# A change to a kernel

A Trainium2 kernel in raw Bass. Each change is traced through the code before it is run; then its result is given, and at the end why.

## The inputs

From the reference program:

~~~python
kernel_name = 'mk_dlrm_tower_d1_rec_r8_a50d77'
~~~

The reference program's inputs, by name, type and shape:

~~~text
dense_ctx: float32 [2048, 16]
ids: int32 [2048, 32]
tbl_0: float32 [125000, 64]
tbl_1: float32 [12500, 64]
tbl_2: float32 [1250, 64]
tbl_3: float32 [12500, 64]
tbl_4: float32 [1000, 64]
tbl_5: float32 [125000, 64]
tbl_6: float32 [12500, 64]
tbl_7: float32 [1000, 64]
tbl_8: float32 [1000, 64]
tbl_9: float32 [1250, 64]
tbl_10: float32 [1250, 64]
tbl_11: float32 [125000, 64]
tbl_12: float32 [1250, 64]
tbl_13: float32 [12500, 64]
tbl_14: float32 [1000, 64]
tbl_15: float32 [1250, 64]
tbl_16: float32 [1000, 64]
tbl_17: float32 [12500, 64]
tbl_18: float32 [1250, 64]
tbl_19: float32 [12500, 64]
tbl_20: float32 [1000, 64]
tbl_21: float32 [12500, 64]
tbl_22: float32 [12500, 64]
tbl_23: float32 [1250, 64]
tbl_24: float32 [1000, 64]
tbl_25: float32 [1250, 64]
tbl_26: float32 [1000, 64]
tbl_27: float32 [1250, 64]
tbl_28: float32 [1000, 64]
tbl_29: float32 [1000, 64]
tbl_30: float32 [1000, 64]
tbl_31: float32 [1000, 64]
W_top1: float32 [512, 512]
b_top1: float32 [512]
W_top2: float32 [512, 256]
b_top2: float32 [256]
W_top3: float32 [256, 1]
L0_rec_W: float32 [496, 64, 64]
~~~

## The kernel

This version passes the check below.

~~~python
from contextlib import ExitStack
import numpy as np
import concourse.bass as bass
from concourse import mybir
F32 = mybir.dt.float32
U32 = mybir.dt.uint32
ALU = mybir.AluOpType
ACT = mybir.ActivationFunctionType
AXIS = mybir.AxisListType
P = 128
BATCH = 2048
F = 32
D = 64
PAIRS = F // 2
BANK = 512
H1, H2 = 512, 256
WIDE = [128, 384, 512, 512, 512]
BLOCKS = len(WIDE)
FROM = [sum(WIDE[:t]) for t in range(BLOCKS)]
SUBS = [n // P for n in WIDE]
KEPT = 4
KEPT_COLS = KEPT * P
SEGS = 2 * 2 * KEPT
ACT_SEGS = 10
CROSSES = [(PAIRS - KEPT) * s for s in SUBS]
NEAR, GROUP = [], []
for n in range(1, PAIRS):
    more = [(m, n) for m in (range(n) if n < KEPT else range(KEPT, n))]
    if n == PAIRS - 1 or n % 4 == 1 and n > 1:
        more.append((None, 3 if n == PAIRS - 1 else n // 4 - 1))
    NEAR += more
    GROUP += [n] * len(more)
NEARS = len(NEAR)
OWN_AT = [NEAR.index((None, g)) for g in range(4)]
STEPS = [NEARS + c for c in CROSSES]
START = [sum(STEPS[:t]) for t in range(BLOCKS + 1)]
CSTART = [sum(CROSSES[:t]) for t in range(BLOCKS + 1)]
CROSS_COL, NEAR_COL, CHUNK_COL = {}, [], []
col = 0
for n in range(1, PAIRS):
    CHUNK_COL.append(col)
    if n >= KEPT:
        CROSS_COL[n] = col
        col += KEPT_COLS
    for p in range(NEARS):
        if GROUP[p] == n:
            NEAR_COL.append(col)
            col += P
CHUNK_COL.append(col)
RING = 3
PSLOTS = 8
CSLOTS = 3
RAWS = 4
ROUNDS = NEARS // 2
BURST = 4
BURSTS = NEARS // BURST
CHUNK_ROUNDS = [16, 16, 6]
SUMMED = len(CHUNK_ROUNDS)
CHUNKS = SUMMED + 1
CHUNK_END = [sum(CHUNK_ROUNDS[:c + 1]) for c in range(SUMMED)]
CROSS_ROW = 12
DENSE_ROWS = 28
MLPS = H1 // P + H2 // P + 1
HALVES = [(o, h) for o in range(MLPS) for h in range(1 if o == MLPS - 1 else 2)]
def chunk_of(r):
    c = next(c for c in range(SUMMED) if r < CHUNK_END[c])
    return c, r - (CHUNK_END[c] - CHUNK_ROUNDS[c])
def schedule():
    order, turns, halves, cross, waiting = [], {}, {}, {}, 0
    reduce = (64 * (SEGS - ACT_SEGS) + 150) / 960
    pool, pe, dve, act = 4.0, 0.0, 0.0, 0.0
    turned, landed, left_done, acc_done = [], [], [], []
    def land(g):
        nonlocal pool
        t, n = divmod(g, PAIRS)
        if n >= KEPT:
            r = t * (PAIRS - KEPT) + n - KEPT - RAWS
            if r >= 0:
                pool = max(pool, turned[r // (PAIRS - KEPT) * PAIRS + KEPT + r % (PAIRS - KEPT)])
        pool += 2.5 * SUBS[t]
        landed.append(pool + 2.5)
    def turn(where):
        nonlocal pe, act
        g = len(turned)
        turns.setdefault(where, []).append(g)
        pe = max(pe, landed[g]) + 0.25 + 0.46 * WIDE[g // PAIRS] / BANK
        act = max(act, pe) + 0.2 + WIDE[g // PAIRS] / 1200
        turned.append(pe)
        if g + 1 < BLOCKS * PAIRS:
            land(g + 1)
    land(0)
    for t in range(BLOCKS):
        here = []
        order.append(here)
        near, far, todo = 0, 0, list(HALVES) if t else []
        crossed = t == 0
        last, since = {}, -9
        def flush(where):
            nonlocal pe
            if todo and todo[0][1] == 1:
                halves.setdefault(where, []).append(todo.pop(0))
                pe += 1.706 * WIDE[t - 1] / BANK + 0.2
        def may_turn():
            g = len(turned)
            if g >= BLOCKS * PAIRS or todo and todo[0][1] == 1:
                return False
            if g // PAIRS == t:
                return pe > landed[g] + 3
            n = g % PAIRS
            free = near > OWN_AT[0] if n < KEPT else near == NEARS or near > NEAR.index((n, PAIRS - 1)) \
                if n < PAIRS - 1 else False
            return g // PAIRS == t + 1 and free and (n < KEPT or far >= (n - KEPT + 1) * SUBS[t]) \
                and len(here) > last.get(n, 0) + 3 and pe > landed[g] + 3
        for i in range(STEPS[t]):
            ready = len(turned) - t * PAIRS
            can_near = near < NEARS and ready > GROUP[near]
            can_far = far < CROSSES[t] and ready > KEPT + far // SUBS[t]
            due = far * (NEARS - 7) < (near - 7) * CROSSES[t]
            while not (can_near or can_far) or not can_near and near < NEARS \
                    and (near < 7 or pe > landed[len(turned)] + 1):
                flush((t, i, 0))
                turn((t, i, 1))
                ready += 1
                can_near = near < NEARS and ready > GROUP[near]
                can_far = far < CROSSES[t] and ready > KEPT + far // SUBS[t]
            since += 1
            if since == 3 and crossed and todo:
                halves.setdefault((t, i, 2), []).append(todo.pop(0))
                pe += 1.706 * WIDE[t - 1] / BANK + 0.4
            u = len(left_done)
            if u >= RING:
                pe = max(pe, left_done[u - RING])
            if can_near and not (can_far and due):
                here.append(near)
                if NEAR[near][0] is None:
                    for n in range(4 * NEAR[near][1], 4 * NEAR[near][1] + 4):
                        last[n] = i
                else:
                    last[NEAR[near][0]] = last[NEAR[near][1]] = i
                near += 1
                pe += 0.853 * WIDE[t] / BANK
                dve = max(dve, pe + 0.2) + (2 * WIDE[t] + 150) / 960
            else:
                here.append(NEARS + far)
                last[KEPT + far // SUBS[t]] = i
                far += 1
                pe += 0.853
                k = len(acc_done)
                if waiting == CSLOTS:
                    dve += waiting * reduce
                    waiting = 0
                if k >= CSLOTS:
                    dve = max(dve, acc_done[k - CSLOTS])
                dve = max(dve, pe + 0.2) + 1.22
                act = max(act, dve + 0.1) + 0.25 * ACT_SEGS
                acc_done.append(act)
                left_done.append(dve)
                waiting += 1
            if here[-1] < NEARS:
                left_done.append(dve)
            if here[-1] >= NEARS or near % BURST:
                continue
            b = near // BURST - 1
            since = 0
            dve += waiting * reduce
            waiting = 0
            if may_turn():
                turn((t, i, 3))
            pe += 1.706 * WIDE[t if b else max(t - 1, 0)] / BANK + 0.38
            if not crossed:
                cross[t, i, 4] = True
                crossed = True
                pe += 0.7
            elif may_turn():
                turn((t, i, 4))
        assert not todo, (t, todo)
    return order, turns, halves, cross
ORDER, TURN_AT, HALF_AT, CROSS_AT = schedule()
NEAR_DONE = [[START[t] + ORDER[t].index(p) + 1 for p in range(NEARS)] for t in range(BLOCKS)]
FAR_DONE = [[START[t] + ORDER[t].index(NEARS + k) + 1 for k in range(CROSSES[t])] for t in range(BLOCKS)]
USED = [[max([NEAR_DONE[t][p] for p in range(NEARS)
              if NEAR[p][0] is None and NEAR[p][1] == n // 4 or NEAR[p][0] is not None and n in NEAR[p]]
             + [FAR_DONE[t][k] for k in range(CROSSES[t]) if KEPT + k // SUBS[t] == n])
         for n in range(PAIRS)] for t in range(BLOCKS)]
PLACES = [(t, i, w) for t in range(BLOCKS) for i in range(STEPS[t]) for w in range(5)]
X, MLP, FOURTH = range(3)
SIDE = []
for place in PLACES:
    SIDE += [(MLP, (place[0] - 1) * MLPS + o + 1) for o, h in HALF_AT.get(place, []) if h == 0]
    SIDE += [(X, g + 1) for g in TURN_AT.get(place, [])]
    SIDE += [(FOURTH, place[0])] if place in CROSS_AT else []
SIDE.append((FOURTH, BLOCKS))
def far_of(t, k):
    return KEPT + k // SUBS[t], k % SUBS[t]
def dlrm_kernel(nc, ids, tables, w_pairs, dense_t, w_top1, b_top1, w_top2, b_top2, w_top3,
                ident_in, sel_in, out):
    ctx = ExitStack()
    with ctx:
        def sb(name, cols, dt=F32):
            return ctx.enter_context(nc.sbuf_tensor(name, [P, cols], dt))
        def ps(name, cols):
            return ctx.enter_context(nc.psum_tensor(name, [P, cols], F32))
        def sem(name):
            return ctx.enter_context(nc.semaphore(name))
        w = sb("w", CHUNK_COL[-1])
        x = sb("x", PAIRS * BANK)
        kept = [sb(f"kept{v}", BANK // P * KEPT_COLS) for v in range(2)]
        raw = sb("raw", RAWS * BANK)
        mixed = sb("mixed", 2 * BANK)
        prods = sb("prods", PSLOTS * 2 * BANK)
        cprods = sb("cprods", CSLOTS * 2 * BANK)
        cz = sb("cz", 2 * BANK)
        z = [sb(f"z{c}", (2 if c < 2 else 1) * BANK) for c in range(CHUNKS)]
        w1 = sb("w1", CHUNKS * H1)
        w2 = sb("w2", (H1 // P) * H2)
        w3 = sb("w3", H2 // P)
        b1 = sb("b1", H1 // P)
        b2 = sb("b2", H2 // P)
        h1 = sb("h1", (H1 // P) * BANK)
        ident = sb("ident", P)
        sel = sb("sel", 62)
        idx = sb("idx", BATCH // P * F, U32)
        left = ps("left", RING * 2 * BANK)
        z_sum = ps("z_sum", BANK)
        side = ps("side", BANK)
        idx_in = [sem(f"idx_in{v}") for v in range(2)]
        consts_in = sem("consts_in")
        w_in = [sem(f"w_in{n}") for n in range(1, PAIRS)]
        top_in = sem("top_in")
        dense_in = sem("dense_in")
        kept_in = [[sem(f"kept_in{v}{n}") for n in range(KEPT)] for v in range(2)]
        gathered = [sem(f"gathered{s}") for s in range(RAWS)]
        slot_free = sem("slot_free")
        x_turned = sem("x_turned")
        x_ready = sem("x_ready")
        mixed_in = sem("mixed_in")
        left_ready = sem("left_ready")
        prods_ready = sem("prods_ready")
        prods_summed = sem("prods_summed")
        cz_clear = sem("cz_clear")
        act_summed = sem("act_summed")
        dve_summed = sem("dve_summed")
        fourth_turned = sem("fourth_turned")
        fourth_ready = sem("fourth_ready")
        z_ready = sem("z_ready")
        mlp_out = sem("mlp_out")
        mlp_taken = sem("mlp_taken")
        y_out = sem("y_out")
        low, high = slice(0, D), slice(D, P)
        def x_pair(t, k, rows=slice(0, P)):
            return x[rows, k * BANK:k * BANK + WIDE[t]]
        def left_bank(u, a, wide, rows=slice(0, P)):
            c = (u % RING * 2 + a) * BANK
            return left[rows, c:c + wide]
        def left_both(u, wide):
            c = u % RING * 2 * BANK
            return left[:, c:c + 2 * BANK].rearrange("p (a n) -> p a n", a=2)[:, :, 0:wide]
        def prods_both(q, wide):
            c = q % PSLOTS * 2 * BANK
            return prods[:, c:c + 2 * wide].rearrange("p (a n) -> p a n", a=2)
        def cprods_segs(k, first, last):
            c = k % CSLOTS * 2 * BANK
            return cprods[:, c + first * D:c + last * D]
        def cz_col(t, k):
            n, s = far_of(t, k)
            return s * P + 32 * (n - KEPT) + CROSS_ROW if n < 8 else BANK + s * P + SEGS * (n - 8)
        def raw_number(g):
            t, n = divmod(g, PAIRS)
            return t * (PAIRS - KEPT) + n - KEPT
        def raw_pair(r):
            return r // (PAIRS - KEPT) * PAIRS + KEPT + r % (PAIRS - KEPT)
        def rows_in(g):
            t, n = divmod(g, PAIRS)
            if n < KEPT:
                return sum(2 * SUBS[v] * 16 for v in range(t % 2, t + 1, 2))
            r = raw_number(g)
            return sum(2 * SUBS[k // (PAIRS - KEPT)] * 16 for k in range(r % RAWS, r + 1, RAWS))
        def z_chunk(t, c, rows=slice(0, P)):
            v = t % 2 * BANK if c < 2 else 0
            return z[c][rows, v:v + WIDE[t]]
        def h2(t, j):
            return z_chunk(t, j)
        def y(t):
            return h1[0:1, 0:WIDE[t]]
        def tail_bank(j):
            return left_bank(START[-1] - 3 + j // 2, j % 2, WIDE[-1])
        block = ctx.enter_context(nc.Block())
        @block.sync
        def _(sp):
            early = SUBS[0] * F
            def mix(t, g):
                sp.wait_ge(x_ready, t * PAIRS + 4 * g + 4)
                if t or g:
                    sp.wait_ge(prods_ready, NEAR_DONE[t if g else t - 1][OWN_AT[g - 1]])
                for rows, a, k, of in ((low, 0, 0, high), (high, 0, 1, low), (high, 1, 2, high), (low, 1, 3, low)):
                    sp.dma_start(mixed[rows, a * BANK:a * BANK + WIDE[t]],
                                 x_pair(t, 4 * g + k, of)).then_inc(mixed_in, 16)
            def dense(t):
                if t >= 1:
                    sp.wait_ge(mlp_out, (t - 1) * MLPS + H1 // P)
                for g in range(4):
                    p = 32 * g + DENSE_ROWS
                    sp.dma_start(z_chunk(t, 2, slice(p, p + 4)),
                                 dense_t[4 * g:4 * g + 4, FROM[t]:FROM[t] + WIDE[t]]).then_inc(dense_in, 16)
            def result(t):
                sp.wait_ge(mlp_taken, t * MLPS + MLPS)
                sp.dma_start(out[:, FROM[t]:FROM[t] + WIDE[t]], y(t)).then_inc(y_out, 16)
            sp.dma_start(idx[:, 0:early], ids[:, 0:early]).then_inc(idx_in[0], 16)
            for n in range(1, PAIRS):
                c = slice(CHUNK_COL[n - 1], CHUNK_COL[n])
                if n >= 4:
                    sp.wait_ge(x_turned, n - 3)
                sp.dma_start(w[:, c], w_pairs[:, c]).then_inc(w_in[n - 1], 16)
                if n == 4:
                    sp.dma_start(idx[:, early:], ids[:, early:]).then_inc(idx_in[1], 16)
                if n in (8, 11, 15):
                    mix(0, (8, 11, 15).index(n))
            sp.dma_start(w1[:, :].rearrange("p (c n) -> p c n", c=CHUNKS),
                         w_top1.rearrange("(c p) n -> p c n", p=P)).then_inc(top_in, 16)
            sp.dma_start(w2[:, :].rearrange("p (c n) -> p c n", c=H1 // P),
                         w_top2.rearrange("(c p) n -> p c n", p=P)).then_inc(top_in, 16)
            sp.dma_start(w3[:, :], w_top3).then_inc(top_in, 16)
            sp.dma_start(b1[:, :], b_top1).then_inc(top_in, 16)
            sp.dma_start(b2[:, :], b_top2).then_inc(top_in, 16)
            dense(0)
            mix(0, 3)
            for t in range(1, BLOCKS):
                mix(t, 0)
                mix(t, 1)
                dense(t)
                mix(t, 2)
                mix(t, 3)
                result(t - 1)
            result(BLOCKS - 1)
            sp.wait_ge(y_out, 16 * BLOCKS)
        @block.gpsimd
        def _(pool):
            for t in range(BLOCKS):
                if t < 2:
                    pool.wait_ge(idx_in[t], 16)
                for n in range(PAIRS):
                    r = raw_number(t * PAIRS + n)
                    if n == 0 and t >= 2:
                        pool.wait_ge(prods_ready, FAR_DONE[t - 2][-1])
                    elif n >= KEPT and r >= RAWS:
                        pool.wait_ge(x_turned, raw_pair(r - RAWS) + 1)
                    pool.sem_inc(slot_free, 1)
                    for h in range(2):
                        for s in range(SUBS[t]):
                            i = (FROM[t] // P + s) * F + 2 * n + h
                            if n < KEPT:
                                c = s * KEPT_COLS + n * P + h * D
                                rows, landed = kept[t % 2][:, c:c + D], kept_in[t % 2][n]
                            else:
                                c = r % RAWS * BANK + s * P + h * D
                                rows, landed = raw[:, c:c + D], gathered[r % RAWS]
                            pool.indirect_dma_start(
                                rows, None, tables[2 * n + h],
                                bass.IndirectOffsetOnAxis(ap=idx[:, i:i + 1], axis=0),
                            ).then_inc(landed, 16)
        @block.tensor
        def _(pe):
            sides = 0
            def side_free():
                nonlocal sides
                if sides:
                    what, count = SIDE[sides - 1]
                    if what == X:
                        pe.wait_ge(x_ready, count)
                    elif what == MLP:
                        pe.wait_ge(mlp_taken, count)
                    else:
                        pe.wait_ge(fourth_ready, count)
                sides += 1
            def turn(g):
                t, n = divmod(g, PAIRS)
                if n < KEPT:
                    pe.wait_ge(kept_in[t % 2][n], rows_in(g))
                else:
                    pe.wait_ge(gathered[raw_number(g) % RAWS], rows_in(g))
                side_free()
                for s in range(SUBS[t]):
                    if n < KEPT:
                        c = s * KEPT_COLS + n * P
                        rows = kept[t % 2][:, c:c + P]
                    else:
                        c = raw_number(g) % RAWS * BANK + s * P
                        rows = raw[:, c:c + P]
                    last = nc.tensor.transpose(side[:, s * P:(s + 1) * P], rows, ident[:, :])
                last.then_inc(x_turned, 1)
            def near(t, p):
                (m, n), c, wide, u = NEAR[p], NEAR_COL[p], WIDE[t], NEAR_DONE[t][p] - 1
                if p == 0 or GROUP[p] > GROUP[p - 1]:
                    if t == 0:
                        pe.wait_ge(w_in[GROUP[p] - 1], 16)
                    pe.wait_ge(x_ready, t * PAIRS + GROUP[p])
                if u >= RING:
                    pe.wait_ge(prods_ready, u - RING + 1)
                if m is None:
                    pe.wait_ge(x_ready, t * PAIRS + 4 * n + 4)
                    nc.tensor.matmul(left_bank(u, 0, wide, low), w[low, c:c + D],
                                     x_pair(t, 4 * n, low), start=True, stop=True)
                    nc.tensor.matmul(left_bank(u, 0, wide, high), w[high, c + D:c + P],
                                     x_pair(t, 4 * n + 1, high), start=True, stop=True)
                    nc.tensor.matmul(left_bank(u, 1, wide, high), w[low, c + D:c + P],
                                     x_pair(t, 4 * n + 2, low), start=True, stop=True)
                    nc.tensor.matmul(left_bank(u, 1, wide, low), w[high, c:c + D],
                                     x_pair(t, 4 * n + 3, high), start=True, stop=True).then_inc(left_ready, 1)
                    return
                nc.tensor.matmul(left_bank(u, 0, wide), w[low, c:c + P], x_pair(t, m, low), start=True, stop=True)
                nc.tensor.matmul(left_bank(u, 1, wide), w[high, c:c + P], x_pair(t, m, high),
                                 start=True, stop=True).then_inc(left_ready, 1)
            def cross(t, k):
                (n, s), u = far_of(t, k), FAR_DONE[t][k] - 1
                c = CROSS_COL[n]
                if s == 0:
                    if t == 0:
                        pe.wait_ge(w_in[n - 1], 16)
                    pe.wait_ge(x_ready, t * PAIRS + n + 1)
                if u >= RING:
                    pe.wait_ge(prods_ready, u - RING + 1)
                cols = slice(n * BANK + s * P, n * BANK + (s + 1) * P)
                nc.tensor.matmul(left_bank(u, 0, BANK), x[low, cols], w[low, c:c + KEPT_COLS], start=True, stop=True)
                nc.tensor.matmul(left_bank(u, 1, BANK), x[high, cols], w[high, c:c + KEPT_COLS],
                                 start=True, stop=True).then_inc(left_ready, 1)
            def reduce(t, r):
                c, s = chunk_of(r)
                if s == 0 and t * SUMMED + c >= 1:
                    pe.wait_ge(z_ready, t * SUMMED + c)
                if c == 2 and s == 0:
                    pe.wait_ge(act_summed, CSTART[t] + (8 - KEPT) * SUBS[t])
                    pe.wait_ge(dve_summed, CSTART[t] + (8 - KEPT) * SUBS[t])
                    for v in range(SUBS[t]):
                        cols = slice(v * P, (v + 1) * P)
                        nc.tensor.matmul(z_sum[:, cols], cz[:, cols], ident[:, :], start=(v == 0), stop=False)
                pe.wait_ge(prods_ready, NEAR_DONE[t][2 * r + 1])
                for g in range(4):
                    moving = prods_both(t * NEARS + 2 * r + g // 2, WIDE[t])[:, g % 2, :]
                    last = nc.tensor.matmul(z_sum[32 * g:32 * g + 32, 0:WIDE[t]],
                                            sel[:, 30 - 2 * s:62 - 2 * s], moving,
                                            start=(s == 0 and c < 2), stop=(s == CHUNK_ROUNDS[c] - 1))
                last.then_inc(prods_summed, 1)
            def fourth(t):
                side_free()
                pe.wait_ge(act_summed, CSTART[t + 1])
                pe.wait_ge(dve_summed, CSTART[t + 1])
                for v in range(SUBS[t]):
                    last = nc.tensor.transpose(side[:, v * P:(v + 1) * P],
                                               cz[:, BANK + v * P:BANK + (v + 1) * P], ident[:, :])
                last.then_inc(fourth_turned, 1)
            def layer1(t, j, c, bank):
                if j == 0:
                    if c == 0 and t == 0:
                        pe.wait_ge(top_in, 16 * 5)
                    if c < SUMMED:
                        pe.wait_ge(z_ready, t * SUMMED + c + 1)
                    else:
                        pe.wait_ge(fourth_ready, t + 1)
                    if c == 2:
                        pe.wait_ge(dense_in, (t + 1) * 4 * 16)
                return nc.tensor.matmul(bank, w1[:, c * H1 + j * P:c * H1 + (j + 1) * P], z_chunk(t, c),
                                        start=(c == 0), stop=(c == CHUNKS - 1))
            def layer2(t, j, c, bank):
                return nc.tensor.matmul(bank, w2[:, c * H2 + j * P:c * H2 + (j + 1) * P],
                                        h1[:, c * BANK:c * BANK + WIDE[t]],
                                        start=(c == 0), stop=(c == H1 // P - 1))
            def layer3(t, c, bank):
                return nc.tensor.matmul(bank[0:1, :], w3[:, c:c + 1], h2(t, c),
                                        start=(c == 0), stop=(c == H2 // P - 1))
            def top(t, o, half):
                bank = side[:, 0:WIDE[t]]
                if half == 0:
                    side_free()
                    if o >= 1:
                        pe.wait_ge(mlp_taken, t * MLPS + o)
                for c in (2 * half, 2 * half + 1):
                    if o < H1 // P:
                        last = layer1(t, o, c, bank)
                    elif o < MLPS - 1:
                        last = layer2(t, o - H1 // P, c, bank)
                    else:
                        last = layer3(t, c, bank)
                if half == 1 or o == MLPS - 1:
                    last.then_inc(mlp_out, 1)
            def finish(t):
                for j in range(H1 // P):
                    if j % 2 == 0:
                        pe.wait_ge(prods_ready, START[-1] - 2 + j // 2)
                    for c in range(2):
                        layer1(t, j, c, tail_bank(j))
                for r in range(ROUNDS - BURST // 2, ROUNDS):
                    reduce(t, r)
                fourth(t)
                for c in range(2, CHUNKS):
                    for j in range(H1 // P):
                        last = layer1(t, j, c, tail_bank(j))
                        if c == CHUNKS - 1:
                            last.then_inc(mlp_out, 1)
                for j in range(H2 // P):
                    for c in range(H1 // P):
                        pe.wait_ge(mlp_taken, t * MLPS + c + 1)
                        last = layer2(t, j, c, tail_bank(4 + j))
                    last.then_inc(mlp_out, 1)
                for c in range(H2 // P):
                    pe.wait_ge(mlp_taken, t * MLPS + H1 // P + c + 1)
                    last = layer3(t, c, side[:, 0:WIDE[t]])
                last.then_inc(mlp_out, 1)
            def serve(place):
                for o, half in HALF_AT.get(place, []):
                    top(place[0] - 1, o, half)
                for g in TURN_AT.get(place, []):
                    turn(g)
                if place in CROSS_AT:
                    fourth(place[0] - 1)
            pe.wait_ge(consts_in, 32)
            for t in range(BLOCKS):
                for i, k in enumerate(ORDER[t]):
                    for place in range(3):
                        serve((t, i, place))
                    if k >= NEARS:
                        cross(t, k - NEARS)
                        continue
                    near(t, k)
                    if k % BURST != BURST - 1:
                        continue
                    serve((t, i, 3))
                    b = k // BURST
                    for r in range(2 * b - 2, 2 * b):
                        if r >= 0:
                            reduce(t, r)
                        elif t >= 1:
                            reduce(t - 1, r + ROUNDS)
                    serve((t, i, 4))
            finish(BLOCKS - 1)
        @block.scalar
        def _(act):
            later = []
            def take_x(g):
                t, n = divmod(g, PAIRS)
                act.wait_ge(x_turned, g + 1)
                if t >= 1:
                    act.wait_ge(prods_ready, USED[t - 1][n])
                nc.scalar.copy(x_pair(t, n), side[:, 0:WIDE[t]]).then_inc(x_ready, 1)
            def sum_cross(t, k):
                n, s = far_of(t, k)
                if t == 0 and k == 0:
                    act.wait_ge(cz_clear, 1)
                if t >= 1 and s == 0 and n == KEPT:
                    act.wait_ge(prods_summed, (t - 1) * ROUNDS + CHUNK_END[1] + 1)
                if t >= 1 and s == 0 and n == 8:
                    act.wait_ge(fourth_turned, t)
                act.wait_ge(prods_ready, FAR_DONE[t][k])
                for e in range(ACT_SEGS):
                    c = cz_col(t, k) + e
                    one = cprods_segs(CSTART[t] + k, e, e + 1)
                    last = nc.scalar.activation(one, one, ACT.Copy, accum_out=cz[:, c:c + 1])
                last.then_inc(act_summed, 1)
            def take_z(t, c):
                act.wait_ge(prods_summed, t * ROUNDS + CHUNK_END[c])
                if c < 2 and t >= 2:
                    act.wait_ge(mlp_out, (t - 1) * MLPS)
                if c == 2 and t >= 1:
                    act.wait_ge(mlp_out, (t - 1) * MLPS + H1 // P)
                if c < 2:
                    last = nc.scalar.copy(z_chunk(t, c), z_sum[:, 0:WIDE[t]])
                else:
                    for g in range(4):
                        rows = slice(32 * g, 32 * g + DENSE_ROWS)
                        last = nc.scalar.copy(z_chunk(t, c, rows), z_sum[rows, 0:WIDE[t]])
                last.then_inc(z_ready, 1)
            def take_fourth(t):
                act.wait_ge(fourth_turned, t + 1)
                if t >= 1:
                    act.wait_ge(mlp_out, (t - 1) * MLPS + H1 // P)
                nc.scalar.copy(z_chunk(t, CHUNKS - 1), side[:, 0:WIDE[t]]).then_inc(fourth_ready, 1)
            def take_mlp(t, o, bank):
                act.wait_ge(mlp_out, t * MLPS + o + 1)
                if o < H1 // P:
                    if o == 0 and t >= 1:
                        act.wait_ge(y_out, t * 16)
                    nc.scalar.activation(h1[:, o * BANK:o * BANK + WIDE[t]], bank, ACT.Relu, bias=b1[:, o:o + 1])\
                        .then_inc(mlp_taken, 1)
                elif o < MLPS - 1:
                    j = o - H1 // P
                    nc.scalar.activation(h2(t, j), bank, ACT.Relu, bias=b2[:, j:j + 1])\
                        .then_inc(mlp_taken, 1)
                else:
                    nc.scalar.copy(y(t), bank[0:1, :]).then_inc(mlp_taken, 1)
            def serve(place):
                for o, half in HALF_AT.get(place, []):
                    if half == 1 or o == MLPS - 1:
                        take_mlp(place[0] - 1, o, side[:, 0:WIDE[place[0] - 1]])
                for g in TURN_AT.get(place, []):
                    take_x(g)
                if place in CROSS_AT:
                    take_fourth(place[0] - 1)
            act.dma_start(ident[:, :], ident_in).then_inc(consts_in, 16)
            act.dma_start(sel[:, :], sel_in).then_inc(consts_in, 16)
            for t in range(BLOCKS):
                for i, k in enumerate(ORDER[t]):
                    for place in range(3):
                        serve((t, i, place))
                    while later and FAR_DONE[later[0][0]][later[0][1]] < START[t] + i:
                        sum_cross(*later.pop(0))
                    if k >= NEARS:
                        later.append((t, k - NEARS))
                        continue
                    if k % BURST != BURST - 1:
                        continue
                    serve((t, i, 3))
                    b = k // BURST
                    if b == 0:
                        while later:
                            sum_cross(*later.pop(0))
                        if t >= 1:
                            take_z(t - 1, SUMMED - 1)
                    elif 2 * b in CHUNK_END:
                        take_z(t, CHUNK_END.index(2 * b))
                    serve((t, i, 4))
            t = BLOCKS - 1
            while later:
                sum_cross(*later.pop(0))
            take_z(t, SUMMED - 1)
            take_fourth(t)
            for j in range(H1 // P):
                take_mlp(t, j, tail_bank(j))
            for j in range(H2 // P):
                take_mlp(t, H1 // P + j, tail_bank(4 + j))
            take_mlp(t, MLPS - 1, side[:, 0:WIDE[t]])
        @block.vector
        def _(dve):
            later = []
            def near(t, p):
                (m, n), wide, u, q = NEAR[p], WIDE[t], NEAR_DONE[t][p] - 1, t * NEARS + p
                if q >= PSLOTS:
                    dve.wait_ge(prods_summed, (q - PSLOTS) // 2 + 1)
                dve.wait_ge(left_ready, u + 1)
                if m is None:
                    dve.wait_ge(mixed_in, (t * 4 + n + 1) * 4 * 16)
                    by = mixed[:, :].rearrange("p (a n) -> p a n", a=2)[:, :, 0:wide]
                else:
                    if p == 0 or GROUP[p] > GROUP[p - 1]:
                        dve.wait_ge(x_ready, t * PAIRS + n + 1)
                    by = x_pair(t, n).rearrange("p (a n) -> p a n", a=1).to_broadcast([P, 2, wide])
                nc.vector.tensor_tensor(prods_both(q, wide), left_both(u, wide), by, ALU.mult).then_inc(prods_ready, 1)
            def cross(t, k):
                (n, s), u, q = far_of(t, k), FAR_DONE[t][k] - 1, CSTART[t] + k
                if q >= CSLOTS:
                    dve.wait_ge(act_summed, q - CSLOTS + 1)
                    dve.wait_ge(dve_summed, q - CSLOTS + 1)
                dve.wait_ge(left_ready, u + 1)
                by = kept[t % 2][:, s * KEPT_COLS:(s + 1) * KEPT_COLS]
                nc.vector.tensor_tensor(cprods_segs(q, 0, SEGS).rearrange("p (a n) -> p a n", a=2),
                                        left_both(u, BANK),
                                        by.rearrange("p (a n) -> p a n", a=1).to_broadcast([P, 2, BANK]),
                                        ALU.mult).then_inc(prods_ready, 1)
            def sum_cross(t, k):
                n, s = far_of(t, k)
                if t == 0 and k == 0:
                    dve.wait_ge(cz_clear, 1)
                if t >= 1 and s == 0 and n == KEPT:
                    dve.wait_ge(prods_summed, (t - 1) * ROUNDS + CHUNK_END[1] + 1)
                if t >= 1 and s == 0 and n == 8:
                    dve.wait_ge(fourth_turned, t)
                dve.wait_ge(prods_ready, FAR_DONE[t][k])
                c = cz_col(t, k)
                nc.vector.tensor_reduce(cz[:, c + ACT_SEGS:c + SEGS],
                                        cprods_segs(CSTART[t] + k, ACT_SEGS, SEGS).rearrange("p (a n) -> p a n", n=D),
                                        AXIS.X, ALU.add).then_inc(dve_summed, 1)
            nc.vector.memset(cz[:, 0:BANK], 0.0).then_inc(cz_clear, 1)
            for t in range(BLOCKS):
                for k in ORDER[t]:
                    if k < NEARS:
                        near(t, k)
                    else:
                        if len(later) == CSLOTS:
                            while later:
                                sum_cross(*later.pop(0))
                        cross(t, k - NEARS)
                        later.append((t, k - NEARS))
                    if k < NEARS and k % BURST == BURST - 1:
                        while later:
                            sum_cross(*later.pop(0))
            while later:
                sum_cross(*later.pop(0))
def pair_number(i, j):
    return i * (F - 1) - i * (i - 1) // 2 + (j - i - 1)
def z_row(p, a):
    c, s = chunk_of(p // 2)
    return c * P + 32 * (2 * (p % 2) + a) + 2 * s
def kernel(**inputs):
    import concourse.bacc as bacc
    from concourse.bass_utils import run_bass_kernel_spmd
    w = inputs["L0_rec_W"]
    w_in = inputs["W_top1"]
    w_pairs = np.zeros((P, CHUNK_COL[-1]), w.dtype)
    w_top1 = np.zeros((CHUNKS * P, H1), w.dtype)
    for q, (m, n) in enumerate(NEAR):
        c = NEAR_COL[q]
        if m is None:
            for k, turned, rows, cols, a, h in ((0, False, 0, 0, 0, 0), (1, True, D, D, 0, 1),
                                                (2, False, 0, D, 1, 1), (3, True, D, 0, 1, 0)):
                p = pair_number(8 * n + 2 * k, 8 * n + 2 * k + 1)
                w_pairs[rows:rows + D, c + cols:c + cols + D] = w[p].T if turned else w[p]
                w_top1[z_row(q, a) + h] = w_in[p]
            continue
        for a in range(2):
            for h in range(2):
                p = pair_number(2 * m + a, 2 * n + h)
                w_pairs[a * D:(a + 1) * D, c + h * D:c + (h + 1) * D] = w[p]
                w_top1[z_row(q, a) + h] = w_in[p]
    for n in range(KEPT, PAIRS):
        row = 2 * P + 32 * (n - KEPT) + CROSS_ROW if n < 8 else 3 * P + SEGS * (n - 8)
        for a in range(2):
            for f in range(2 * KEPT):
                p = pair_number(f, 2 * n + a)
                w_pairs[a * D:(a + 1) * D, CROSS_COL[n] + f * D:CROSS_COL[n] + (f + 1) * D] = w[p].T
                w_top1[row + a * 2 * KEPT + f] = w_in[p]
    for g in range(4):
        row = 2 * P + 32 * g + DENSE_ROWS
        w_top1[row:row + 4] = w_in[F * (F - 1) // 2 + 4 * g:F * (F - 1) // 2 + 4 * g + 4]
    sel = np.zeros((P, 62), w.dtype)
    sel[:D, 30] = 1
    sel[D:, 31] = 1
    arrays = {
        "ids": np.ascontiguousarray(inputs["ids"].reshape(BATCH // P, P, F).transpose(1, 0, 2)).reshape(P, -1),
        "w_pairs": w_pairs,
        "dense_t": np.ascontiguousarray(inputs["dense_ctx"].T),
        "w_top1": w_top1,
        "b_top1": np.ascontiguousarray(inputs["b_top1"].reshape(H1 // P, P).T),
        "w_top2": np.ascontiguousarray(inputs["W_top2"]),
        "b_top2": np.ascontiguousarray(inputs["b_top2"].reshape(H2 // P, P).T),
        "w_top3": np.ascontiguousarray(inputs["W_top3"].reshape(H2 // P, P).T),
        "ident": np.eye(P, dtype=w.dtype),
        "sel": sel,
    }
    for f in range(F):
        arrays[f"tbl_{f}"] = np.ascontiguousarray(inputs[f"tbl_{f}"])
    nc = bacc.Bacc("TRN2", target_bir_lowering=False, num_devices=1)
    ap = {}
    for name, a in arrays.items():
        dt = U32 if name == "ids" else mybir.dt.from_np(a.dtype)
        ap[name] = nc.dram_tensor(f"in_{name}", a.shape, dt, kind="ExternalInput").ap()
    out = nc.dram_tensor("out_y", (1, BATCH), F32, kind="ExternalOutput").ap()
    dlrm_kernel(nc, ap["ids"], [ap[f"tbl_{f}"] for f in range(F)], ap["w_pairs"], ap["dense_t"], ap["w_top1"],
                ap["b_top1"], ap["w_top2"], ap["b_top2"], ap["w_top3"], ap["ident"], ap["sel"], out)
    arrays["ids"] = arrays["ids"].view(np.uint32)
    result = run_bass_kernel_spmd(nc, [{f"in_{k}": v for k, v in arrays.items()}], core_ids=[0])
    return result.results[0]["out_y"].reshape(BATCH, 1)
~~~

## The check

Each version is built for the chip and then run in the instruction-level simulator with its race detector on. The run must end, and the outputs must be finite and agree with the reference within bounds. A version can fail by a data race, a semaphore race, a deadlock, NaN or inf, wrong values, a read of memory that it has not written, or a refusal by the build. The simulator fills memory that was never written with NaN and refuses most reads of bytes that still belong to an earlier tile.

## Change 1, to the kernel above

~~~diff
--- before.py
+++ after.py
@@ -94,7 +94,7 @@
         order.append(here)
         near, far, todo = 0, 0, list(HALVES) if t else []
         crossed = t == 0
-        last, since = {}, -9
+        last = {}
         def flush(where):
             nonlocal pe
             if todo and todo[0][1] == 1:
@@ -123,10 +123,6 @@
                 ready += 1
                 can_near = near < NEARS and ready > GROUP[near]
                 can_far = far < CROSSES[t] and ready > KEPT + far // SUBS[t]
-            since += 1
-            if since == 3 and crossed and todo:
-                halves.setdefault((t, i, 2), []).append(todo.pop(0))
-                pe += 1.706 * WIDE[t - 1] / BANK + 0.4
             u = len(left_done)
             if u >= RING:
                 pe = max(pe, left_done[u - RING])
@@ -161,11 +157,12 @@
             if here[-1] >= NEARS or near % BURST:
                 continue
             b = near // BURST - 1
-            since = 0
             dve += waiting * reduce
             waiting = 0
             if may_turn():
                 turn((t, i, 3))
+            else:
+                flush((t, i, 3))
             pe += 1.706 * WIDE[t if b else max(t - 1, 0)] / BANK + 0.38
             if not crossed:
                 cross[t, i, 4] = True
@@ -173,6 +170,9 @@
                 pe += 0.7
             elif may_turn():
                 turn((t, i, 4))
+            elif todo:
+                halves.setdefault((t, i, 4), []).append(todo.pop(0))
+                pe += 1.706 * WIDE[t - 1] / BANK + 0.2
         assert not todo, (t, todo)
     return order, turns, halves, cross
 ORDER, TURN_AT, HALF_AT, CROSS_AT = schedule()
~~~

### Trace

1. Hunks, in order.
 - `last = {}` drops the counter `since`.
 - The block at place 2 (`since == 3 and crossed and todo`) goes.
 - `since = 0` goes, and `else: flush((t, i, 3))` lets a second half sit at place 3.
 - `elif todo: halves.setdefault((t, i, 4), ...)` puts the next half at place 4.
 - Touched: HALF_AT, the modelled `pe`, hence possibly ORDER and TURN_AT, the order of uses of bank `side`, and when `mlp_out` and `mlp_taken` rise.

2. Names: is `since` still read? All its reads are removed. `flush` is defined above its new call and shares `todo`. No engine instruction or wait is removed.

3. Can a turn or `fourth` enter `side` between two halves? After half 0 at (t,i,4), `todo[0][1] == 1`. `may_turn` then returns False, so the next burst reaches `flush` at place 3. The forced turn calls `flush((t, i, 0))` before `turn((t, i, 1))`. In burst 0 `todo[0]` is (0,0), so both flushes do nothing and place 4 takes `cross`. No place can split an accumulation.

4. Does place 4 ever pop a half 1? A pending half 1 was flushed at place 3, and a place 3 turn requires that no half 1 is pending. So place 4 always pops a half 0. SIDE lists MLP, X, FOURTH per place; both `serve` bodies use that order. ACT skips half 0 except for o = 6, matching `last.then_inc(mlp_out, 1)`.

5. Place 4 issues o half 0 soon after o-1 half 1. PE waits in `side_free` and `pe.wait_ge(mlp_taken, t * MLPS + o)`. ACT's `take_mlp` is at its own place 3, ahead of `take_z`. With b = 8, ACT's `take_z(t, 0)` needs `prods_summed` t*38+16, from reduces 14 and 15, which PE issues before place 4. No cycle, and the bank is read before it is overwritten.

6. ACT before place 3 may run `sum_cross`. It takes those with FAR_DONE below START[t]+i, whose `left` PE issued earlier. For n = 8 it waits `fourth_turned`; crosses begin no earlier than near 7, after burst 0 where `fourth` stands.

7. Does the assert on `todo` hold? NEARS = 6 + 66 + 4 = 76, so 19 bursts; HALVES has 13 entries. Without turns, o = 0 opens at b = 1, closes at b = 2, and o = 6 lands at b = 7. A 512-wide gather costs 10 us per pair in the model; a burst costs about 4*1.22 us plus some 2.5 crosses at 1.8 us, near 9 to 10 us. With about one turn per burst, an output takes about two bursts: opens near b = 1, 3, 5, 7, 9, 11, 13. Five bursts stay spare. For width 384 the gather is 7.5 us and the burst about 7, similar. The exact `landed` trace is not computed here, so some doubt remains.

8. SP: `dense(t)` waits for `mlp_out` (t-1)*7+4 and stands before `mix(t, 2)`, needed by near (None, 2) at index 53, burst 13. Under step 7, layer 1 closes near b = 8, or b = 5 without turns. The ring is not starved and SP proceeds. `result(t - 1)` after `mix(t, 3)` needs only count t*7, reached within tile t.

9. Earlier or later MLP against buffers. z[0], z[1]: `take_z` for t >= 2 waits `mlp_out` (t-1)*7, covering tile t-2. z[2], z[3]: (t-1)*7+4. h1 block 0 holds `y`; `take_mlp` with o = 0 waits `y_out` t*16. Layer 1 reads wait on `z_ready`, `fourth_ready`, `dense_in`. Each is a count, true for any placement.

10. Could a changed ORDER break other waits? NEAR_DONE, FAR_DONE and USED are rebuilt from it. `take_x` waits `USED[t - 1][n]`, and `may_turn` still demands three steps past the last use. Pool waits on `x_turned` and FAR_DONE. `finish` uses START, which is unchanged, and its first `side_free` takes the last SIDE entry but one.

11. PSUM: halves write `side` only, while the near and cross matmuls between them write `left`. The Trainium skill's PSUM page says `first_mm` clears bits only in the bank containing the output, so the open group in `side` survives. Half 1 then adds with `start` False.

12. Weighing: no fault found. The riskiest access is the `side` group held open from place 4 to the next place 3; `if g >= BLOCKS * PAIRS or todo and todo[0][1] == 1: return False` and the `flush` before the forced turn close it. The remaining risk is the build-time assert or late halves if turns crowd place 4. A pass is forecast.

Verdict before the run: it passes the check (chance of passing: 88 in 100).

### Result

The version deadlocked.

~~~text
DeadlockException: Deadlock detected!
simulate(): machine quiescent with 54 timeline(s) still parked — deadlock:
  core 0 I-1712: parked on SemWait { wait: SyncWait { sync_type: semaphore, id: 133, ant_name: Some("x_turned"), wait_mode: sem_ge_imm, wait_value: Some(69), wait_reg: None }, receive_overhead_ns: 8 }
  core 0 I-188: parked on SemWait { wait: SyncWait { sync_type: semaphore, id: 145, ant_name: Some("mlp_out"), wait_mode: sem_ge_imm, wait_value: Some(18), wait_reg: None }, receive_overhead_ns: 0 }
  core 0 I-4516: parked on SemWait { wait: SyncWait { sync_type: semaphore, id: 137, ant_name: Some("prods_ready"), wait_mode: sem_ge_imm, wait_value: Some(410), wait_reg: None }, receive_overhead_ns: 29 }
[cut]
~~~

## Trying a fix

The `mlp_out` line, value 18, fits `dense(3)` on SP: (3-1)*7+4. The `prods_ready` line, value 410, fits `near` at u = 412, tile 3 step 88. `due` puts near 53, (None, 2), at step 53+32 = 85, u = 409, whose product makes count 410. DVE's wait there for `mix(3, 2)` is likely in the cut part. SP issues that mix only after `dense(3)`, and PE cannot pass step 88 to finish tile 2's output 3. `x_turned` 69 is likely Pool's wait for turn 68. The new `elif todo` gives turns priority over halves at place 4, so layer 1 likely closes too late. The repair must free the mixes from MLP progress: `dense(t)` moves behind `mix(t, 3)` for all t >= 1, beside `result(t - 1)`, whatever the schedule.

~~~diff
--- before.py
+++ after.py
@@ -328,7 +328,7 @@
                 mix(t, 0)
                 mix(t, 1)
-                dense(t)
                 mix(t, 2)
                 mix(t, 3)
+                dense(t)
                 result(t - 1)
             result(BLOCKS - 1)
~~~

All four mixes of a tile now need only `x_ready` and `prods_ready`, so PE can reach the late halves. The assert on `todo` places every half within tile t, and `result(t - 1)` already needs a later count there. `dense(t)` keeps its `mlp_out` wait, and its rows are first read by tile t's layer 1 in tile t+1 or `finish`. No buffer or count changes. A second fault hidden by late halves is the remaining risk, and it seems small. Chance of passing: 88 in 100.

The patched version passed the check.

The pass confirms that the move breaks the cycle, so it cures the fault; the patched version was not run on a chip. The try's DVE and Pool waits were guesses at left-out lines or owners. The printed lines name no engine for the `mlp_out` wait either: ACT's `take_mlp(2, 3)` waits for the same 18, so that line alone does not single out `dense(3)`. By the `due` formula, with every pair turned, step 88 of tile 3 is `cross` (far 33) and not `near`; the wait for 410 is the same in both, so the argument stands. The forecast's "need only `x_ready` and `prods_ready`" is too narrow: for t >= 2 the mixes still follow `result(t - 2)`. The earlier issue of `dense(t)` is given up. Serving halves before `elif may_turn()` is another, untested place.

## Why change 1 failed

The rule comes from the code: SP issues in order, so a wait on an MLP count ahead of `mix(t, 2)` holds back everything that needs that mix, including the PE steps that raise the count when they stand behind a step that needs it, as in tile 3. Before the change, the `since == 3` block served a half whatever `may_turn()` said, which kept layer 1 early enough. A chip with these streams would hang too (not run).

The trace in hindsight. Step 8 went wrong. It found the exact chain, `dense(t)` before `mix(t, 2)` before index 53, and closed it with "Under step 7, layer 1 closes near b = 8"; its conclusion "The ring is not starved and SP proceeds" is false for tile 3. Step 7 had admitted "The exact `landed` trace is not computed here", and its averages put "about one turn per burst" on every tile; the timeline built on them, with the output that closes layer 1 opening near b = 7, is false for tile 3. Its check concerned the assert, which allows all 19 bursts, whereas in tile 3 SP needs the eighth half before place 3 of burst 13.

Running `schedule()` and comparing the place of (3, 1) in HALF_AT with `ORDER[3].index(53)` would have shown it. Place 4 gives turns priority with no such deadline for a half, where the old place 2 did not ask `may_turn()`; noting that would have shown that averages were not enough.

Step 9's "true for any placement" holds for overwrites but not for progress: the same counts can close a cycle. Step 12 named late halves as a risk but did not link them to step 8. Steps 3, 4 and 11 stand.

To carry over. When a change moves producers inside a computed issue schedule, compare each moved increment's position, tile by tile, with the deadline set by any in-order queue that waits on it before serving something the same producer needs. An assert that the work finishes within the tile does not prove that deadline.
